# A change to a kernel

A Trainium2 kernel in raw Bass. Each change is traced through the code before it is run; then its result is given, and at the end why.

## The inputs

The reference program's inputs, by name, type and shape:

~~~text
x: float32 [100000, 128]
src: int32 [50000]
dst: int32 [50000]
edge_attr_16: float32 [50000, 16]
edge_weight: float32 [50000]
L0_gnn_lin_w: float32 [3, 128, 128]
L0_gnn_edge_w1: float32 [3, 16, 128]
L0_gnn_edge_b1: float32 [3, 128]
L0_gnn_edge_w2: float32 [3, 128, 128]
L0_gnn_edge_b2: float32 [3, 128]
L0_gnn_bias: float32 [3, 128]
L0_gnn_ln_w: float32 [3, 128]
L0_gnn_ln_b: float32 [3, 128]
L1_gnn_W: float32 [128, 128]
~~~

## The kernel

This version passes the check below. Parts that the changes do not touch are left out, as marked.

~~~python
import concourse.bass as bass
from concourse import mybir
from contextlib import ExitStack
N = 100000
E = 50000
D = 128
DE = 16
LAYERS = 3
P = 128
GT = 4
GROUPS = -(-E // (P * GT))
ITERS = GROUPS // 2
TILES = GROUPS * GT
EP = TILES * P
GE = GT * P
# ... lines 16 to 25 left out
class Count:
    def __init__(self, sem, per=1, credit=None):
        self.sem, self.per = sem, per
        self.credit = 2 * per if credit is None else credit
    def done(self, n, k=None):
        return n * self.per + (self.credit + (self.per if k is None else k))
    def free(self, n):
        return n * self.per + (self.credit - self.per)
def gnn(nc, t):
# ... lines 35 to 37 left out
    with ctx:
        def sb(name, shape, dt=f32):
            return ctx.enter_context(nc.sbuf_tensor(name, shape, dt))
        def ps(name):
            return ctx.enter_context(nc.psum_tensor(name, [P, GE], f32))
        def sem(name):
            return ctx.enter_context(nc.semaphore(name))
        ident = sb("ident", [P, P])
        lin_w = sb("lin_w", [P, LAYERS * D])
        edge_w2 = sb("edge_w2", [P, LAYERS * D])
        edge_w1 = sb("edge_w1", [DE + 1, LAYERS * D])
        out_w = sb("out_w", [P, D])
        ln_w = sb("ln_w", [P, LAYERS * D])
        ln_b = sb("ln_b", [P, LAYERS * D])
        last_bias = sb("last_bias", [P, D])
        carry = sb("carry", [3, LAYERS * D])
# ... lines 54 to 59 left out
        is_tail_b = sb("is_tail_b", [P, TILES])
# ... lines 61 to 68 left out
        tmp_b = sb("tmp_b", [P, TILES])
# ... lines 70 to 73 left out
        src_a = sb("src_a", [P, TILES], i32)
        dst_a = sb("dst_a", [P, TILES], i32)
# ... lines 76 to 83 stand in the diff
        own = sb("own", [P, 2 * TILES])
        src_row_idx = sb("src_row_idx", [P, TILES], i32)
# ... lines 86 to 88 left out
        before = sb("before", [P, GT * GE])
        dis_t = sb("dis_t", [TQ, GT * P])
        first_head = sb("first_head", [TQ, GT])
        first_idx = sb("first_idx", [TQ, GT], i32)
        first_v = sb("first_v", [TQ, GT * D])
# ... lines 94 to 99 stand in the diff
        stage_idx = sb("stage_idx", [P, 2 * GT], i32)
        stage_idx2 = sb("stage_idx2", [P, 2 * GT], i32)
        stage_idx3 = sb("stage_idx3", [P, 2 * GT], i32)
        stage_row = sb("stage_row", [P, 2 * 2 * GT])
        stage_cols = sb("stage_cols", [P, 2 * 4 * GT])
        gat = sb("gat", [P, 2 * GE])
        rows = sb("rows", [P, 2 * GE], i32)
        rows_src = sb("rows_src", [P, 2 * GE], i32)
        attr = sb("attr", [DE + 1, 2 * GE])
        rank3 = sb("rank3", [3, 2 * GE])
        eq = sb("eq", [P, 2 * GE])
        same_src = attr_s
        rT = sb("rT", [P, GE])
# ... lines 113 to 124 stand in the diff
            return psU[q][b % 2][0:rows, (b // 2) * P:(b // 2 + 1) * P]
        def dram(name, shape, dt=f32):
            return nc.dram_tensor(name, shape, dt, kind="Internal").ap()
        node_tab = dram("node_tab", (N, 2))
        attr_d = dram("attr_d", (DE + 1, EP))
# ... lines 130 to 135 left out
        credits_ = sem("credits_")
        loaded = sem("loaded")
        zeroed = sem("zeroed")
        v_zeroed = sem("v_zeroed")
        dve_step = sem("dve_step")
# ... lines 141 to 154 left out
        own_kept = Count(sem("own_kept"))
        x_in = [sem("x_in0"), sem("x_in1")]
        x_based = Count(sem("x_based"))
        base_out = [sem("base_out0"), sem("base_out1")]
        dup_rows = [sem("dup_rows0"), sem("dup_rows1")]
        dup_done = Count(sem("dup_done"))
        idx_ready = sem("idx_ready")
        staged = sem("staged")
        gathered = [sem("gathered0"), sem("gathered1")]
        xd_in = [sem("xd_in0"), sem("xd_in1")]
        x1_out = [sem("x1_out0"), sem("x1_out1")]
        rows_in = [sem("rows_in0"), sem("rows_in1")]
        stored = [sem("stored0"), sem("stored1")]
        var_ready = sem("var_ready")
        root_ready = sem("root_ready")
        sum_var = Count(sem("sum_var"))
        sum_root = Count(sem("sum_root"))
        row_var = Count(sem("row_var"))
        row_root = Count(sem("row_root"))
        normed = Count(sem("normed"))
        g_ready = Count(sem("g_ready"))
        T_done = Count(sem("T_done"))
        hT_ready = Count(sem("hT_ready"))
# ... lines 178 to 183 stand in the diff
        carried = Count(sem("carried"), GT)
        stat_done = Count(sem("stat_done"), GT)
        U_free = Count(sem("U_free"))
        y_ready = Count(sem("y_ready"))
        act_done = Count(sem("act_done"))
        h_ready = Count(sem("h_ready"))
        x1_ready = Count(sem("x1_ready"))
        zz_ready = Count(sem("zz_ready"))
        T2_done = Count(sem("T2_done"))
        zT_ready = Count(sem("zT_ready"))
        V_done = Count(sem("V_done"))
# ... lines 195 to 198 left out
        eqs_ready = Count(sem("eqs_ready"))
        M_done = Count(sem("M_done"))
        m_ready = Count(sem("m_ready"))
        C_done = Count(sem("C_done"))
        c_ready = Count(sem("c_ready"))
        def G(l, i, q):
            return i * 2 + (GROUPS * l + q)
        def cut(buf, q, b, w=P):
            return buf[:, (q * GT + b) * w:(q * GT + b + 1) * w]
        def part(buf, q, w=GE):
            return buf[:, q * w:(q + 1) * w]
        block = ctx.enter_context(nc.Block())
        @block.sync
        def _(sp):
            def load(dst, src):
                sp.dma_start(dst, src).then_inc(loaded, 16)
# ... lines 215 to 224 left out
            load(ew_a[:, :], t["ew_a"])
            load(before[:, :], t["before"])
            load(lin_w[:, :].rearrange("p (l d) -> p l d", l=LAYERS), t["lin_w"].rearrange("l p d -> p l d"))
            load(edge_w2[:, :].rearrange("p (l d) -> p l d", l=LAYERS), t["edge_w2"].rearrange("l p d -> p l d"))
            load(edge_w1[:, :].rearrange("p (l d) -> p l d", l=LAYERS), t["edge_w1"].rearrange("l p d -> p l d"))
# ... lines 230 to 235 stand in the diff
            sp.dma_start(attr_s[:, :], t["attr_t"].rearrange("j (c r) -> (j c) r", c=8)).then_inc(attr_loaded, 16)
            sp.wait_ge(zeroed, 1)
# ... lines 238 to 241 left out
            for l in range(2):
                sp.dma_start(h_tab[l][0:1, :], zeros[0:1, 0:D]).then_inc(stored[l], 16)
# ... lines 244 to 314 left out
        def _(pool):
            steps = [0]
            def hold(s, value):
                if isinstance(value, int):
                    pool.wait_ge(s, value)
                    return
                r = pool.to_reg(value)
                pool.wait_ge(credits_, 1)
                pool.wait_ge(s, r)
# ... lines 324 to 370 left out
            for l in range(LAYERS):
                last = l == LAYERS - 1
                if l:
                    for q in range(2):
                        pool.wait_ge(stored[q], 16 + 16 * ITERS * l)
# ... lines 376 to 381 left out
                def layer(i, first):
                    for q in range(2):
                        n = G(l, i, q)
                        at = i * (-2 * GT) + (GROUPS - 1 - q) * GT
                        hold(T_done.sem, T_done.free(n))
# ... lines 387 to 391 left out
                        pool.tensor_copy(part(stage_idx, q, GT), idx[:, bass.ds(at, GT)]).then_inc(staged, 1)
                        hold(staged, i * 2 + (steps[0] + q + 1))
                        for b in reversed(range(GT)):
                            pool.indirect_dma_start(
                                cut(gat, q, b), None, table[:, :],
                                bass.IndirectOffsetOnAxis(ap=cut(stage_idx, q, b, 1), axis=0),
                                bounds_check=bound, oob_is_err=False).then_inc(gathered[q], 16)
                        if last:
                            for b in range(GT):
                                pool.indirect_dma_start(
# ... lines 402 to 416 stand in the diff
                pool.wait_ge(x1_out[q], 16 * GT * ITERS)
            pool.wait_ge(v_zeroed, 16)
            for j in range(GT):
                pool.indirect_dma_start(
                    first_v[:, j * D:(j + 1) * D], None, v_tab[:, :],
                    bass.IndirectOffsetOnAxis(ap=first_idx[:, j:j + 1], axis=0),
                    bounds_check=tab_bound, oob_is_err=False).then_inc(firsts_in, 16)
            def add_messages(i, first):
                for q in range(2):
                    n = i * 2 + q
                    hold(c_ready.sem, c_ready.done(n))
                    if q or not first:
                        hold(added, n * (16 * GT))
                    pool.tensor_copy(part(stage_idx, 0, GT), add_idx[:, bass.ds(n * GT, GT)]).then_inc(staged, 1)
                    hold(staged, n + (steps[0] + 1))
                    for b in range(GT):
                        pool.indirect_dma_start(
                            out[:, :], bass.IndirectOffsetOnAxis(ap=cut(stage_idx, 0, b, 1), axis=0),
                            cut(ho, q, b), None, bounds_check=out_bound,
                            oob_is_err=True, compute_op=ALU.add).then_inc(added, 16)
            peeled(add_messages)
            pool.wait_ge(added, 16 * GT * GROUPS)
        @block.vector
        def _(dve):
            v = nc.vector
            chain = [0]
            def link(ins):
                chain[0] += 1
# ... lines 445 to 457 stand in the diff
            v.tensor_tensor(tmp_b[:, :], is_head_b[:, :], pos1, ALU.mult)
            link(v.scalar_tensor_tensor(tail_b[:, :], pos1, -FAR, is_tail_b[:, :], ALU.add, ALU.mult))
            link(v.tensor_scalar(tail_b[:, :], tail_b[:, :], FAR, None, ALU.add))
            v.tensor_tensor_scan(head_b[:, :], tmp_b[:, :], tmp_b[:, :], 0.0, ALU.max, ALU.max)
# ... lines 462 to 548 left out
            dve.wait_ge(dup_done.sem, dup_done.done(GROUPS - 1))
# ... lines 550 to 553 left out
            dve.wait_ge(own_kept.sem, own_kept.done(GROUPS - 1))
# ... lines 555 to 557 left out
            v.tensor_scalar(tmp_a[:, :], ow[:, :, 1], 1e-30, None, ALU.max).then_inc(var_ready, 1)
            dve.wait_ge(root_ready, 3)
            link(v.reciprocal(tmp_a[:, :], tmp_a[:, :]))
            link(v.tensor_tensor(cc[:, :, 3], tmp_a[:, :], earlier[:, :], ALU.mult))
            v.engine_nop().then_inc(idx_ready, 1)
# ... lines 563 to 653 stand in the diff
                    n = i * 2 + q
                    dve.wait_ge(m_ready.sem, m_ready.free(n))
                    v.tensor_copy(part(stage_cols, q, 4 * GT),
                                  cols_out[:, bass.ds(n * (4 * GT), 4 * GT)]).then_inc(dve_step, 1)
                    dve.wait_ge(dve_step, n + (start + 1))
                    dve.wait_ge(v_loaded[q], i * 48 + 48)
                    dve.wait_ge(C_done.sem, C_done.free(n))
# ... lines 661 to 668 left out
        def _(act):
            a = nc.scalar
            act.wait_ge(credits_, 1)
# ... lines 672 to 675 left out
            a.activation(sc[:, 2:3], mv[:, 1:2], ACT.Sqrt, bias=eps[:, :]).then_inc(root_ready, 1)
            with act.Fori(0, ITERS) as i:
                for q in range(2):
                    act.wait_ge(own_in[q], i * (16 * GT) + 16 * GT)
                    a.copy(own[:, bass.ds((i * 2 + q) * (2 * GT), 2 * GT)],
# ... lines 681 to 741 stand in the diff
                for q in range(2):
                    n = i * 2 + q
                    act.wait_ge(M_done.sem, M_done.done(n))
                    for b in range(GT):
                        c = (q * GT + b) * 4 + 3
                        ins = a.activation(z[:, b * P:(b + 1) * P], psZ[:, b * P:(b + 1) * P], ACT.Copy,
                                           scale=stage_cols[:, c:c + 1])
                    ins.then_inc(m_ready.sem, 1)
                    act.wait_ge(C_done.sem, C_done.done(n))
                    act.wait_ge(staged, n + 2 * ITERS * (2 + LAYERS))
                    a.copy(part(ho, q), psT[:, :]).then_inc(c_ready.sem, 1)
        @block.tensor
# ... lines 754 to 760 stand in the diff
            pe.wait_ge(seam_up, 2)
            T.matmul(psS[:, 2 * P:2 * P + 1], seam_row[0:1, 2 * P:3 * P], ident[0:1, 0:1], start=True, stop=True)
            T.matmul(psS[:, 2 * P + 1:2 * P + 2], seam_row[0:1, 3 * P:4 * P], ident[0:1, 0:1],
                     start=True, stop=True).then_inc(seam_down, 1)
            pe.wait_ge(turned_loaded, 16 * (GT + 1))
# ... lines 766 to 826 stand in the diff
                    pe.wait_ge(v_loaded[q], i * 48 + 48)
# ... lines 828 to 855 left out
    prev, after = np.concatenate([none, dst_p[:-1]]), np.concatenate([dst_p[1:], none])
# ... lines 857 to 859 left out
    before = (c[None, None, :] < (c.reshape(GT, P).T)[:, :, None]).astype(np.float32).reshape(P, GT * GE)
# ... lines 861 to 883 left out
~~~

## The check

Each version is built for the chip and then run in the instruction-level simulator with its race detector on. The run must end, and the outputs must be finite and agree with the reference within bounds. A version can fail by a data race, a semaphore race, a deadlock, NaN or inf, wrong values, a read of memory that it has not written, or a refusal by the build. The simulator fills memory that was never written with NaN and refuses most reads of bytes that still belong to an earlier tile.

## Change 1, to the kernel above

~~~diff
--- before.py
+++ after.py
@@ -76,8 +76,8 @@
         dst_a_prev = sb("dst_a_prev", [P, TILES], i32)
         dump_a = sb("dump_a", [P, TILES])
         ew_a = sb("ew_a", [P, TILES])
-        is_head_a = sb("is_head_a", [P, TILES])
-        tmp_a = sb("tmp_a", [P, TILES])
+        is_head_a = is_tail_b
+        tmp_a = tmp_b
         src_f = sb("src_f", [P, TILES])
         cols = sb("cols", [P, TILES * 4])
         cols_out = sb("cols_out", [P, TILES * 4])
@@ -94,6 +94,7 @@
         attr_s = sb("attr_s", [P, EP // 8])
         root_s = sb("root_s", [P, EP // 8])
         y, ho, x1, v_in, zz = (root_s[:, k * 2 * GE:(k + 1) * 2 * GE] for k in range(5))
+        zT = root_s[:, 10 * GE:11 * GE]
         xin = sb("xin", [P, 2 * CW])
         xout = sb("xout", [P, 2 * CW])
         base = sb("base", [P, D])
@@ -113,12 +114,18 @@
         hT = sb("hT", [P, GE])
         z = sb("z", [P, GE])
         xd = sb("xd", [P, 2 * GE])
+        z2 = sb("z2", [P, GE])
+        ln_cols = sb("ln_cols", [P, 2 * LAYERS])
         stats = sb("stats", [P, GT * 6])
+        rstats = sb("rstats", [P, GT * 6])
+        rmv = sb("rmv", [P, 2 * GT * 2])
+        rsc = sb("rsc", [P, 2 * GT * 2])
         mv = sb("mv", [P, 2 * GT * 2])
         sc = sb("sc", [P, 2 * GT * 2])
         eps = sb("eps", [P, 1])
         junk = root_s[:, 0:GT * GE]
         psT, psR, psZ = (ps(n) for n in ("psT", "psR", "psZ"))
+        psH = ps("psH")
         psS = psZ
         psU = [[ps("psU00"), ps("psU01")], [ps("psU10"), ps("psU11")]]
         def sums(q, b, rows=P):
@@ -178,6 +185,7 @@
         R_done = Count(sem("R_done"))
         rT_ready = Count(sem("rT_ready"))
         Z_done = Count(sem("Z_done"))
+        zr_ready = Count(sem("zr_ready"))
         z_ready = Count(sem("z_ready"))
         eq_ready = Count(sem("eq_ready"))
         U_done = Count(sem("U_done"), GT)
@@ -230,6 +238,9 @@
             load(out_w[:, :], t["out_w"])
             load(ln_w[:, :], t["ln_w"].rearrange("(o l) d -> o (l d)", o=1).broadcast_to([P, LAYERS * D]))
             load(ln_b[:, :], t["ln_b"].rearrange("(o l) d -> o (l d)", o=1).broadcast_to([P, LAYERS * D]))
+            with nc.allow_non_contiguous_dma(reason="six columns"):
+                load(ln_cols[:, 0:LAYERS], t["ln_w"].rearrange("l d -> d l"))
+                load(ln_cols[:, LAYERS:2 * LAYERS], t["ln_b"].rearrange("l d -> d l"))
             load(last_bias[:, :], t["bias"][LAYERS - 1:LAYERS, :].broadcast_to([P, D]))
             load(carry[1:2, :], t["bias"].rearrange("(o l) d -> o (l d)", o=1))
             load(carry[2:3, :], t["edge_b2"].rearrange("(o l) d -> o (l d)", o=1))
@@ -402,15 +413,18 @@
                                     cut(xd, q, b), None, t["x"][:, :],
                                     bass.IndirectOffsetOnAxis(ap=cut(stage_idx2, q, b, 1), axis=0),
                                     bounds_check=node_bound, oob_is_err=False).then_inc(xd_in[q], 16)
-                    if last:
-                        for q in range(2):
-                            hold(x1_ready.sem, x1_ready.done(i * 2 + q))
-                            for b in range(GT):
-                                pool.indirect_dma_start(
-                                    out[:, :], bass.IndirectOffsetOnAxis(ap=cut(stage_idx3, q, b, 1), axis=0),
-                                    cut(x1, q, b), None, bounds_check=node_bound,
-                                    oob_is_err=False).then_inc(x1_out[q], 16)
+                        if last and (q or not first):
+                            send_x1(*((i, 0) if q else (i - 1, 1)))
+                def send_x1(i, q):
+                    hold(x1_ready.sem, x1_ready.done(i * 2 + q))
+                    for b in range(GT):
+                        pool.indirect_dma_start(
+                            out[:, :], bass.IndirectOffsetOnAxis(ap=cut(stage_idx3, q, b, 1), axis=0),
+                            cut(x1, q, b), None, bounds_check=node_bound,
+                            oob_is_err=False).then_inc(x1_out[q], 16)
                 peeled(layer)
+                if last:
+                    send_x1(ITERS - 1, 1)
                 steps[0] += 2 * ITERS
             for q in range(2):
                 pool.wait_ge(stored[q], 16 + 16 * ITERS * LAYERS)
@@ -445,13 +459,13 @@
                 ins.then_inc(dve_step, 1)
                 dve.wait_ge(dve_step, chain[0])
             for c in (sum_var, sum_root, row_var, row_root, own_kept, x_based, dup_done, normed, g_ready, T_done, hT_ready, R_done, rT_ready,
-                      Z_done, z_ready, eq_ready, U_done, carried, stat_done, U_free, y_ready, act_done, h_ready,
+                      Z_done, zr_ready, z_ready, eq_ready, U_done, carried, stat_done, U_free, y_ready, act_done, h_ready,
                       x1_ready, zz_ready, T2_done, zT_ready, V_done, eqs_ready, M_done, m_ready, C_done,
                       c_ready):
                 dve.sem_inc(c.sem, c.credit)
             dve.sem_inc(credits_, 1)
             v.memset(eps[:, :], LN_EPS)
-            dve.wait_ge(loaded, 16 * 22)
+            dve.wait_ge(loaded, 16 * 24)
             pos1, tile0, tile1 = (pos_b[:, k * TILES:(k + 1) * TILES] for k in range(3))
             v.tensor_tensor(is_head_b[:, :], dst_b[:, :], dst_b_prev[:, :], ALU.not_equal)
             link(v.tensor_tensor(is_tail_b[:, :], dst_b[:, :], dst_b_next[:, :], ALU.not_equal))
@@ -563,91 +577,144 @@
             for l in range(LAYERS):
                 first, last = l == 0, l == LAYERS - 1
                 LW = slice(l * D, (l + 1) * D)
-                K = 6 if first or last else 3
-                start = chain[0]
-                with dve.Fori(0, ITERS) as i:
-                    for q in range(2):
-                        n = G(l, i, q)
-                        k = [0]
-                        def step(ins, alone=False):
-                            k[0] += 1
-                            ins.then_inc(dve_step, 1)
-                            value = i * (2 * K) + (start + q * K + k[0])
-                            if alone:
-                                value = dve.to_reg(value)
-                                dve.wait_ge(credits_, 1)
-                            dve.wait_ge(dve_step, value)
-                        def stc(c):
-                            return part(stage_cols, q, 4 * GT).rearrange("p (b k) -> p b k", k=4)[:, :, c]
-                        def col(buf, b, c, w):
-                            return buf[:, q * w * GT + b * w + c:q * w * GT + b * w + c + 1]
-                        m2 = part(mv, q, 2 * GT).rearrange("p (b k) -> p b k", k=2)
-                        s2 = part(sc, q, 2 * GT).rearrange("p (b k) -> p b k", k=2)
-                        dve.wait_ge(act_done.sem, act_done.free(n))
-                        step(v.tensor_copy(part(stage_cols, q, 4 * GT),
-                                           cols[:, bass.ds(i * (-8 * GT) + (GROUPS - 1 - q) * (4 * GT), 4 * GT)]))
-                        if first:
-                            dve.wait_ge(gathered[q], i * (16 * GT) + 16 * GT)
-                            for b in range(GT):
-                                ins = v.bn_stats(stats[:, 6 * b:6 * b + 6], cut(gat, q, b))
-                            step(ins, alone=True)
-                            for b in range(GT):
-                                ins = v.bn_aggr(m2[:, b, :], stats[:, 6 * b:6 * b + 6])
-                            ins.then_inc(row_var.sem, 1)
-                            dve.wait_ge(row_root.sem, row_root.done(n))
-                            step(v.reciprocal(s2[:, :, 0], s2[:, :, 0]))
-                            step(v.tensor_tensor(s2[:, :, 0], s2[:, :, 0], stc(3), ALU.mult))
-                            v.scalar_tensor_tensor(s2[:, :, 1], m2[:, :, 0], -1.0, s2[:, :, 0],
-                                                   ALU.mult, ALU.mult).then_inc(normed.sem, 1)
+                start, k = [chain[0]], [0]
+                K = (14, 8, 16)[l]
+                def step(ins, i, alone=False):
+                    k[0] += 1
+                    ins.then_inc(dve_step, 1)
+                    settle(dve_step, i * K + (start[0] + k[0]), alone)
+                def settle(s, value, alone=True):
+                    if alone and not isinstance(value, int):
+                        value = dve.to_reg(value)
+                        dve.wait_ge(credits_, 1)
+                    dve.wait_ge(s, value)
+                def mvs(q):
+                    return part(mv, q, 2 * GT).rearrange("p (b k) -> p b k", k=2)
+                def scs(q):
+                    return part(sc, q, 2 * GT).rearrange("p (b k) -> p b k", k=2)
+                def stc(q, c):
+                    return part(stage_cols, q, 4 * GT).rearrange("p (b k) -> p b k", k=4)[:, :, c]
+                def col(buf, q, b, c, w):
+                    at = (q * GT + b) * w + c
+                    return buf[:, at:at + 1]
+                def row_stats(buf, q, at, i):
+                    r = part(rmv, q, 2 * GT).rearrange("p (b k) -> p b k", k=2)
+                    for b in range(GT):
+                        ins = v.bn_stats(rstats[:, 6 * b:6 * b + 6], cut(buf, q, b))
+                    step(ins, i, alone=True)
+                    for b in range(GT):
+                        ins = v.bn_aggr(r[:, b, :], rstats[:, 6 * b:6 * b + 6])
+                    ins.then_inc(row_var.sem, 1)
+                def row_scales(q, at, done, extra, i):
+                    r = part(rmv, q, 2 * GT).rearrange("p (b k) -> p b k", k=2)
+                    s2 = part(rsc, q, 2 * GT).rearrange("p (b k) -> p b k", k=2)
+                    dve.wait_ge(row_root.sem, row_root.done(at))
+                    step(v.reciprocal(s2[:, :, 0], s2[:, :, 0]), i)
+                    if extra is not None:
+                        step(v.tensor_tensor(s2[:, :, 0], s2[:, :, 0], extra, ALU.mult), i)
+                    v.scalar_tensor_tensor(s2[:, :, 1], r[:, :, 0], -1.0, s2[:, :, 0],
+                                           ALU.mult, ALU.mult).then_inc(done.sem, 1)
+                def norm_stats(i, q, i0):
+                    dve.wait_ge(g_ready.sem, g_ready.free(G(l, i, q)))
+                    dve.wait_ge(gathered[q], i * (16 * GT) + 16 * GT)
+                    row_stats(gat, q, None, i0)
+                def norm_scales(i, q, i0):
+                    at = i * (-4 * 2 * GT) + (GROUPS - 1 - q) * (4 * GT)
+                    dis_src = cols[:, bass.ds(at, 4 * GT)].rearrange("p (b k) -> p b k", k=4)[:, :, 3]
+                    row_scales(q, G(l, i, q), normed, dis_src, i0)
+                def columns(i, q, i0):
+                    dve.wait_ge(act_done.sem, act_done.free(G(l, i, q)))
+                    step(v.tensor_copy(part(stage_cols, q, 4 * GT),
+                                       cols[:, bass.ds(i * (-8 * GT) + (GROUPS - 1 - q) * (4 * GT), 4 * GT)]), i0)
+                def equal(i, q, bs):
+                    n = G(l, i, q)
+                    if bs[0] == GT - 1:
                         dve.wait_ge(rows_in[q], i * 48 + (48 * (ITERS * l + 1)))
                         dve.wait_ge(U_done.sem, U_done.free(n))
-                        for b in range(GT):
-                            ins = v.tensor_scalar(cut(eq, q, b), cut(rows, q, b), col(stage_cols, b, 0, 4),
-                                                  None, ALU.is_equal)
+                    for b in bs:
+                        ins = v.tensor_scalar(cut(eq, q, b), cut(rows, q, b), col(stage_cols, q, b, 0, 4),
+                                              None, ALU.is_equal)
+                    if bs[-1] == 0:
                         ins.then_inc(eq_ready.sem, 1)
-                        if first:
-                            dve.wait_ge(g_ready.sem, g_ready.done(n))
-                        for s, b in enumerate(reversed(range(GT))):
-                            dve.wait_ge(U_done.sem, U_done.done(n, s + 1))
-                            v.tensor_copy(carry[0:1, LW], sums(q, b, 1)).then_inc(carried.sem, 1)
-                            ins = v.bn_stats(stats[:, 6 * b:6 * b + 6], sums(q, b))
-                            ins.then_inc(stat_done.sem, 1)
-                        all_stats = dve.to_reg(stat_done.done(n))
-                        dve.wait_ge(credits_, 1)
-                        dve.wait_ge(stat_done.sem, all_stats)
-                        for b in range(GT):
-                            ins = v.bn_aggr(m2[:, b, :], stats[:, 6 * b:6 * b + 6])
-                        step(ins)
-                        v.tensor_tensor(s2[:, :, 0], m2[:, :, 1], stc(2), ALU.mult).then_inc(sum_var.sem, 1)
-                        dve.wait_ge(sum_root.sem, sum_root.done(n))
-                        step(v.reciprocal(s2[:, :, 0], s2[:, :, 0]))
-                        v.tensor_tensor(s2[:, :, 0], s2[:, :, 0], stc(1), ALU.mult)
-                        for b in range(GT):
-                            ins = v.scalar_tensor_tensor(cut(y, q, b), sums(q, b),
-                                                         col(mv, b, 0, 2), ln_w[:, LW], ALU.subtract, ALU.mult)
-                        ins.then_inc(U_free.sem, 1)
-                        dve.wait_ge(U_free.sem, U_free.done(n))
-                        for b in range(GT):
-                            ins = v.scalar_tensor_tensor(cut(y, q, b), cut(y, q, b), col(sc, b, 0, 2),
-                                                         ln_b[:, LW], ALU.mult, ALU.add)
-                        ins.then_inc(y_ready.sem, 1)
-                        if last:
-                            m = i * 2 + q
-                            dve.wait_ge(h_ready.sem, h_ready.done(m))
-                            dve.wait_ge(xd_in[q], i * (16 * GT) + 16 * GT)
-                            step(v.tensor_tensor(part(x1, q), part(xd, q), part(y, q), ALU.add))
-                            for b in range(GT):
-                                ins = v.bn_stats(stats[:, 6 * b:6 * b + 6], cut(x1, q, b))
-                            step(ins, alone=True)
-                            for b in range(GT):
-                                ins = v.bn_aggr(m2[:, b, :], stats[:, 6 * b:6 * b + 6])
-                            ins.then_inc(row_var.sem, 1)
-                            dve.wait_ge(row_root.sem, row_root.done(m + GROUPS))
-                            step(v.reciprocal(s2[:, :, 0], s2[:, :, 0]))
-                            v.scalar_tensor_tensor(s2[:, :, 1], m2[:, :, 0], -1.0, s2[:, :, 0],
-                                                   ALU.mult, ALU.mult).then_inc(x1_ready.sem, 1)
-                        assert k[0] == K, (l, k[0])
-                chain[0] += K * 2 * ITERS
+                def join(i, q):
+                    n = G(l, i, q)
+                    dve.wait_ge(zr_ready.sem, zr_ready.done(G(l - 1, i, q)))
+                    for b in reversed(range(GT)):
+                        zb = z[:, b * P:(b + 1) * P]
+                        ins = v.scalar_tensor_tensor(z2[:, b * P:(b + 1) * P], psH[:, b * P:(b + 1) * P],
+                                                     col(stage_cols, q, b, 3, 4), zb, ALU.mult, ALU.add)
+                    ins.then_inc(z_ready.sem, 1)
+                def take(i, q, s):
+                    b = GT - 1 - s
+                    dve.wait_ge(U_done.sem, U_done.done(G(l, i, q), s + 1))
+                    v.tensor_copy(carry[0:1, LW], sums(q, b, 1)).then_inc(carried.sem, 1)
+                    v.bn_stats(stats[:, 6 * b:6 * b + 6], sums(q, b)).then_inc(stat_done.sem, 1)
+                def finish(i, q, i0):
+                    n = G(l, i, q)
+                    m2, s2 = mvs(q), scs(q)
+                    settle(stat_done.sem, stat_done.done(n))
+                    for b in range(GT):
+                        ins = v.bn_aggr(m2[:, b, :], stats[:, 6 * b:6 * b + 6])
+                    step(ins, i0)
+                    v.tensor_tensor(s2[:, :, 0], m2[:, :, 1], stc(q, 2), ALU.mult).then_inc(sum_var.sem, 1)
+                    dve.wait_ge(sum_root.sem, sum_root.done(n))
+                    step(v.reciprocal(s2[:, :, 0], s2[:, :, 0]), i0)
+                    step(v.tensor_tensor(s2[:, :, 0], s2[:, :, 0], stc(q, 1), ALU.mult), i0)
+                    if not last:
+                        v.scalar_tensor_tensor(s2[:, :, 1], m2[:, :, 0], -1.0, s2[:, :, 0],
+                                               ALU.mult, ALU.mult).then_inc(y_ready.sem, 1)
+                        return
+                    for b in range(GT):
+                        ins = v.scalar_tensor_tensor(cut(y, q, b), sums(q, b), col(mv, q, b, 0, 2),
+                                                     ln_w[:, LW], ALU.subtract, ALU.mult)
+                    ins.then_inc(U_free.sem, 1)
+                    dve.wait_ge(U_free.sem, U_free.done(i * 2 + q))
+                    for b in range(GT):
+                        ins = v.scalar_tensor_tensor(cut(y, q, b), cut(y, q, b), col(sc, q, b, 0, 2),
+                                                     ln_b[:, LW], ALU.mult, ALU.add)
+                    step(ins, i0)
+                    dve.wait_ge(xd_in[q], i * (16 * GT) + 16 * GT)
+                    dve.wait_ge(zz_ready.sem, zz_ready.free(i * 2 + q))
+                    step(v.scalar_tensor_tensor(part(x1, q), part(y, q), 0.0, part(xd, q), ALU.max, ALU.add), i0)
+                    row_stats(x1, q, None, i0)
+                    row_scales(q, i * 2 + (GROUPS + q), x1_ready, None, i0)
+                def one(i, q, more, more2):
+                    nx = (i, 1) if q == 0 else (i + 1, 0)
+                    if more:
+                        columns(*nx, i)
+                    take(i, q, 0)
+                    if more:
+                        equal(*nx, (3, 2))
+                    take(i, q, 1)
+                    if more:
+                        equal(*nx, (1, 0))
+                    if first and more2:
+                        norm_stats(i + 1, q, i)
+                    take(i, q, 2)
+                    if more and not first:
+                        join(*nx)
+                    take(i, q, 3)
+                    if first and more2:
+                        norm_scales(i + 1, q, i)
+                    finish(i, q, i)
+                if first:
+                    for q in range(2):
+                        norm_stats(0, q, 0)
+                        norm_scales(0, q, 0)
+                columns(0, 0, 0)
+                equal(0, 0, (3, 2, 1, 0))
+                if not first:
+                    join(0, 0)
+                start[0] += k[0]
+                k[0] = 0
+                with dve.Fori(0, ITERS - 1) as i:
+                    for q in range(2):
+                        one(i, q, True, True)
+                assert k[0] == K, (l, k[0])
+                k[0] = 0
+                one(ITERS - 1, 0, True, False)
+                one(ITERS - 1, 1, False, False)
+                chain[0] = start[0] + K * (ITERS - 1) + k[0]
             start = chain[0]
             with dve.Fori(0, ITERS) as i:
                 for q in range(2):
@@ -681,61 +748,115 @@
                            part(stage_row, q, 2 * GT)).then_inc(own_kept.sem, 1)
             act.wait_ge(var_ready, 3)
             a.activation(tmp_a[:, :], tmp_a[:, :], ACT.Sqrt).then_inc(root_ready, 1)
-            def roots(done, var, q):
-                s = part(sc, q, 2 * GT).rearrange("p (b k) -> p b k", k=2)[:, :, 0]
+            def roots(done, to, var, q):
+                s = part(to, q, 2 * GT).rearrange("p (b k) -> p b k", k=2)[:, :, 0]
                 a.activation(s, var, ACT.Sqrt, bias=eps[:, :]).then_inc(done.sem, 1)
+            def second(buf, q, c):
+                return part(buf, q, 2 * GT).rearrange("p (b k) -> p b k", k=2)[:, :, c]
             for l in range(LAYERS):
                 first, last = l == 0, l == LAYERS - 1
                 table = v_tab if last else h_tab[l]
-                with act.Fori(0, ITERS) as i:
+                def norm_root(i, q):
+                    act.wait_ge(row_var.sem, row_var.done(G(l, i, q)))
+                    roots(row_root, rsc, second(rmv, q, 1), q)
+                def norm(i, q):
+                    act.wait_ge(normed.sem, normed.done(G(l, i, q)))
+                    for b in range(GT):
+                        c = (q * GT + b) * 2
+                        ins = a.activation(cut(gat, q, b), cut(gat, q, b), ACT.Relu,
+                                           bias=rsc[:, c + 1:c + 2], scale=rsc[:, c:c + 1])
+                    ins.then_inc(g_ready.sem, 1)
+                def turned(i, q):
+                    act.wait_ge(T_done.sem, T_done.done(G(l, i, q)))
+                    if first:
+                        a.copy(hT[:, :], psT[:, :]).then_inc(hT_ready.sem, 1)
+                    else:
+                        a.activation(hT[:, :], psT[:, :], ACT.Relu, bias=ln_cols[:, LAYERS + l - 1:LAYERS + l],
+                                     scale=ln_cols[:, l - 1:l]).then_inc(hT_ready.sem, 1)
+                def mlp(i, q):
+                    act.wait_ge(R_done.sem, R_done.done(G(l, i, q)))
+                    a.activation(rT[:, :], psR[:, :], ACT.Relu).then_inc(rT_ready.sem, 1)
+                def keep_z(i, q):
+                    n = G(l, i, q)
+                    act.wait_ge(Z_done.sem, Z_done.done(n))
+                    if first:
+                        a.copy(z2[:, :], psZ[:, :]).then_inc(z_ready.sem, 1)
+                    else:
+                        act.wait_ge(z_ready.sem, z_ready.done(n) - 1)
+                        a.copy(z[:, :], psZ[:, :]).then_inc(zr_ready.sem, 1)
+                def store(i, q):
+                    act.wait_ge(act_done.sem, act_done.done(G(l, i, q)))
+                    act.dma_start(
+                        table[1:EP + 1, :].rearrange("(c p) d -> p c d", p=P)[
+                            :, bass.ds(i * (-2 * GT) + (GROUPS - 1 - q) * GT, GT), :],
+                        part(ho, q).rearrange("p (b d) -> p b d", b=GT)).then_inc(stored[q], 16)
+                def sum_roots(i, q):
+                    act.wait_ge(sum_var.sem, sum_var.done(G(l, i, q)))
+                    roots(sum_root, sc, second(sc, q, 0), q)
+                def keep_normed(i, q):
+                    act.wait_ge(y_ready.sem, y_ready.done(G(l, i, q)))
+                    act.wait_ge(stored[q], i * 16 + (16 + 16 * ITERS * l))
+                    for b in range(GT):
+                        c = (q * GT + b) * 2
+                        ins = a.activation(cut(ho, q, b), sums(q, b), ACT.Identity,
+                                           bias=sc[:, c + 1:c + 2], scale=sc[:, c:c + 1])
+                    ins.then_inc(act_done.sem, 1)
+                    store(i, q)
+                def x1_root(i, q):
+                    act.wait_ge(row_var.sem, row_var.done(i * 2 + (GROUPS + q)))
+                    roots(row_root, rsc, second(rmv, q, 1), q)
+                def x1_norm(i, q):
+                    act.wait_ge(x1_ready.sem, x1_ready.done(i * 2 + q))
+                    act.wait_ge(T2_done.sem, T2_done.done(i * 2 + q) - 1)
+                    for b in range(GT):
+                        c = (q * GT + b) * 2
+                        ins = a.activation(zz[:, b * P:(b + 1) * P], cut(x1, q, b), ACT.Relu,
+                                           bias=rsc[:, c + 1:c + 2], scale=rsc[:, c:c + 1])
+                    ins.then_inc(zz_ready.sem, 1)
+                def keep_v(i, q):
+                    m = i * 2 + q
+                    act.wait_ge(T2_done.sem, T2_done.done(m))
+                    a.copy(zT[:, :], psT[:, :]).then_inc(zT_ready.sem, 1)
+                    act.wait_ge(V_done.sem, V_done.done(m))
+                    act.wait_ge(stored[q], i * 16 + (16 + 16 * ITERS * l))
+                    a.copy(part(ho, q), psR[:, :]).then_inc(act_done.sem, 1)
+                    store(i, q)
+                def one(i, q, more, more2, back=True):
+                    nx = (i, 1) if q == 0 else (i + 1, 0)
+                    before = (i, 0) if q == 1 else (i - 1, 1)
+                    if last and back:
+                        keep_v(*before)
+                    if more:
+                        turned(*nx)
+                        mlp(*nx)
+                        if first and more2:
+                            norm_root(i + 1, q)
+                        keep_z(*nx)
+                    sum_roots(i, q)
+                    if not last:
+                        keep_normed(i, q)
+                    if first and more2:
+                        norm(i + 1, q)
+                    if last:
+                        x1_root(i, q)
+                        x1_norm(i, q)
+                if first:
                     for q in range(2):
-                        n = G(l, i, q)
-                        m = i * 2 + q
-                        if first:
-                            act.wait_ge(row_var.sem, row_var.done(n))
-                            roots(row_root, part(mv, q, 2 * GT).rearrange("p (b k) -> p b k", k=2)[:, :, 1], q)
-                            act.wait_ge(normed.sem, normed.done(n))
-                            for b in range(GT):
-                                c = (q * GT + b) * 2
-                                ins = a.activation(cut(gat, q, b), cut(gat, q, b), ACT.Relu,
-                                                   bias=sc[:, c + 1:c + 2], scale=sc[:, c:c + 1])
-                            ins.then_inc(g_ready.sem, 1)
-                        act.wait_ge(T_done.sem, T_done.done(n))
-                        a.copy(hT[:, :], psT[:, :]).then_inc(hT_ready.sem, 1)
-                        act.wait_ge(R_done.sem, R_done.done(n))
-                        a.activation(rT[:, :], psR[:, :], ACT.Relu).then_inc(rT_ready.sem, 1)
-                        act.wait_ge(Z_done.sem, Z_done.done(n))
-                        a.copy(z[:, :], psZ[:, :]).then_inc(z_ready.sem, 1)
-                        act.wait_ge(sum_var.sem, sum_var.done(n))
-                        roots(sum_root, part(sc, q, 2 * GT).rearrange("p (b k) -> p b k", k=2)[:, :, 0], q)
-                        act.wait_ge(y_ready.sem, y_ready.done(n))
-                        act.wait_ge(stored[q], i * 16 + (16 + 16 * ITERS * l))
-                        if not last:
-                            for b in range(GT):
-                                c = (q * GT + b) * 4
-                                ins = a.activation(cut(ho, q, b), cut(y, q, b), ACT.Relu,
-                                                   scale=stage_cols[:, c + 1:c + 2])
-                            ins.then_inc(act_done.sem, 1)
-                            act.wait_ge(act_done.sem, act_done.done(n))
-                        else:
-                            a.activation(part(y, q), part(y, q), ACT.Relu).then_inc(h_ready.sem, 1)
-                            act.wait_ge(row_var.sem, row_var.done(m + GROUPS))
-                            roots(row_root, part(mv, q, 2 * GT).rearrange("p (b k) -> p b k", k=2)[:, :, 1], q)
-                            act.wait_ge(x1_ready.sem, x1_ready.done(m))
-                            for b in range(GT):
-                                c = (q * GT + b) * 2
-                                ins = a.activation(zz[:, b * P:(b + 1) * P], cut(x1, q, b), ACT.Relu,
-                                                   bias=sc[:, c + 1:c + 2], scale=sc[:, c:c + 1])
-                            ins.then_inc(zz_ready.sem, 1)
-                            act.wait_ge(T2_done.sem, T2_done.done(m))
-                            a.copy(hT[:, :], psT[:, :]).then_inc(zT_ready.sem, 1)
-                            act.wait_ge(V_done.sem, V_done.done(m))
-                            a.copy(part(ho, q), psR[:, :]).then_inc(act_done.sem, 1)
-                            act.wait_ge(act_done.sem, act_done.done(n))
-                        act.dma_start(
-                            table[1:EP + 1, :].rearrange("(c p) d -> p c d", p=P)[
-                                :, bass.ds(i * (-2 * GT) + (GROUPS - 1 - q) * GT, GT), :],
-                            part(ho, q).rearrange("p (b d) -> p b d", b=GT)).then_inc(stored[q], 16)
+                        norm_root(0, q)
+                        norm(0, q)
+                turned(0, 0)
+                mlp(0, 0)
+                keep_z(0, 0)
+                if last:
+                    one(0, 0, True, True, back=False)
+                    one(0, 1, True, True)
+                with act.Fori(1 if last else 0, ITERS - 1) as i:
+                    for q in range(2):
+                        one(i, q, True, True)
+                one(ITERS - 1, 0, True, False)
+                one(ITERS - 1, 1, False, False)
+                if last:
+                    keep_v(ITERS - 1, 1)
             for q in range(2):
                 act.wait_ge(stored[q], 16 + 16 * ITERS * LAYERS)
             with act.Fori(0, ITERS) as i:
@@ -754,7 +875,7 @@
         def _(pe):
             T = nc.tensor
             pe.wait_ge(credits_, 1)
-            pe.wait_ge(loaded, 16 * 22)
+            pe.wait_ge(loaded, 16 * 24)
             pe.wait_ge(seam_up, 1)
             T.transpose(psS[0:1, 0:P], seam[:, 0:1], ident[:, :])
             T.transpose(psS[0:1, P:2 * P], seam[:, 1:2], ident[:, :]).then_inc(seam_flat, 1)
@@ -766,61 +887,111 @@
             for j in range(GT):
                 ins = T.transpose(psR[:, j * TQ:(j + 1) * TQ], dis_t[:, j * P:(j + 1) * P], ident[0:TQ, 0:TQ])
             ins.then_inc(dis_turned, 1)
+            pe.wait_ge(idx_ready, 1)
             for l in range(LAYERS):
                 first, last = l == 0, l == LAYERS - 1
                 LW = slice(l * D, (l + 1) * D)
-                if first:
-                    pe.wait_ge(idx_ready, 1)
-                with pe.Fori(0, ITERS) as i:
-                    for q in range(2):
-                        n = G(l, i, q)
-                        m = i * 2 + q
-                        if first:
-                            pe.wait_ge(g_ready.sem, g_ready.done(n))
-                        else:
-                            pe.wait_ge(gathered[q], i * (16 * GT) + (16 * GT * (ITERS * l + 1)))
-                        pe.wait_ge(hT_ready.sem, hT_ready.done(n) - 1)
-                        if last:
-                            pe.wait_ge(zT_ready.sem, zT_ready.done(m) - 1)
-                        for b in range(GT):
-                            ins = T.transpose(psT[:, b * P:(b + 1) * P], cut(gat, q, b), ident[:, :])
-                        ins.then_inc(T_done.sem, 1)
-                        pe.wait_ge(rows_in[q], i * 48 + (48 * (ITERS * l + 1)))
-                        pe.wait_ge(rT_ready.sem, rT_ready.done(n) - 1)
-                        if last:
-                            pe.wait_ge(act_done.sem, act_done.done(n) - 1)
-                        pe.wait_ge(credits_, 1)
-                        T.matmul(psR[:, :], edge_w1[:, LW], part(attr, q), start=True, stop=True).then_inc(R_done.sem, 1)
+                def turn(i, q):
+                    n = G(l, i, q)
+                    if first:
+                        pe.wait_ge(g_ready.sem, g_ready.done(n))
+                    else:
+                        pe.wait_ge(gathered[q], i * (16 * GT) + (16 * GT * (ITERS * l + 1)))
+                    pe.wait_ge(hT_ready.sem, hT_ready.done(n) - 1)
+                    for b in range(GT):
+                        ins = T.transpose(psT[:, b * P:(b + 1) * P], cut(gat, q, b), ident[:, :])
+                    ins.then_inc(T_done.sem, 1)
+                def mlp(i, q):
+                    n = G(l, i, q)
+                    pe.wait_ge(rT_ready.sem, rT_ready.done(n) - 1)
+                    rows = i * 48 + (48 * (ITERS * l + 1))
+                    rows = rows if isinstance(rows, int) else pe.to_reg(rows)
+                    pe.wait_ge(credits_, 1)
+                    pe.wait_ge(rows_in[q], rows)
+                    T.matmul(psR[:, :], edge_w1[:, LW], part(attr, q), start=True, stop=True).then_inc(R_done.sem, 1)
+                def per_edge(i, q, bs):
+                    n = G(l, i, q)
+                    if bs[0] == GT - 1:
                         pe.wait_ge(hT_ready.sem, hT_ready.done(n))
                         pe.wait_ge(rT_ready.sem, rT_ready.done(n))
                         pe.wait_ge(z_ready.sem, z_ready.done(n) - 1)
-                        for b in range(GT):
-                            zb = psZ[:, b * P:(b + 1) * P]
-                            T.matmul(zb, hT[:, b * P:(b + 1) * P], lin_w[:, LW], start=True, stop=False)
-                            ins = T.matmul(zb, rT[:, b * P:(b + 1) * P], edge_w2[:, LW], start=False, stop=True)
+                        if not first:
+                            pe.wait_ge(zr_ready.sem, zr_ready.done(G(l - 1, i, q)) - 1)
+                    for b in bs:
+                        zb = psZ[:, b * P:(b + 1) * P]
+                        hb = zb if first else psH[:, b * P:(b + 1) * P]
+                        T.matmul(hb, hT[:, b * P:(b + 1) * P], lin_w[:, LW], start=True, stop=not first)
+                        ins = T.matmul(zb, rT[:, b * P:(b + 1) * P], edge_w2[:, LW], start=not first, stop=True)
+                    if bs[-1] == 0:
                         ins.then_inc(Z_done.sem, 1)
+                def tile_sum(i, q, s):
+                    n, b = G(l, i, q), GT - 1 - s
+                    if s == 0:
                         pe.wait_ge(z_ready.sem, z_ready.done(n))
                         pe.wait_ge(eq_ready.sem, eq_ready.done(n))
-                        pe.wait_ge(U_free.sem, U_free.free(n))
-                        for s, b in enumerate(reversed(range(GT))):
-                            ub = sums(q, b)
-                            if s >= 2:
-                                pe.wait_ge(stat_done.sem, stat_done.done(n, s - 1))
-                            T.matmul(ub, cut(eq, q, b), z[:, b * P:(b + 1) * P], start=True, stop=False)
-                            pe.wait_ge(credits_, 1)
-                            pe.wait_ge(carried.sem, carried.done(n, s))
-                            T.matmul(ub, rank3[:, (q * GT + b) * P:(q * GT + b + 1) * P], carry[:, LW],
-                                     start=False, stop=True).then_inc(U_done.sem, 1)
                         if last:
-                            pe.wait_ge(zz_ready.sem, zz_ready.done(m))
-                            for b in range(GT):
-                                ins = T.transpose(psT[:, b * P:(b + 1) * P], zz[:, b * P:(b + 1) * P], ident[:, :])
-                            ins.then_inc(T2_done.sem, 1)
-                            pe.wait_ge(zT_ready.sem, zT_ready.done(m))
-                            for b in range(GT):
-                                ins = T.matmul(psR[:, b * P:(b + 1) * P], hT[:, b * P:(b + 1) * P], out_w[:, :],
-                                               start=True, stop=True)
-                            ins.then_inc(V_done.sem, 1)
+                            pe.wait_ge(U_free.sem, U_free.free(i * 2 + q))
+                        else:
+                            pe.wait_ge(act_done.sem, act_done.free(n))
+                    if s >= 2:
+                        pe.wait_ge(stat_done.sem, stat_done.done(n, s - 1))
+                    T.matmul(sums(q, b), cut(eq, q, b), z2[:, b * P:(b + 1) * P], start=True, stop=False)
+                def tile_carry(i, q, s):
+                    n, b = G(l, i, q), GT - 1 - s
+                    value = carried.done(n, s)
+                    value = value if isinstance(value, int) else pe.to_reg(value)
+                    pe.wait_ge(credits_, 1)
+                    pe.wait_ge(carried.sem, value)
+                    T.matmul(sums(q, b), rank3[:, (q * GT + b) * P:(q * GT + b + 1) * P], carry[:, LW],
+                             start=False, stop=True).then_inc(U_done.sem, 1)
+                def turn_x1(i, q):
+                    pe.wait_ge(zz_ready.sem, zz_ready.done(i * 2 + q))
+                    for b in range(GT):
+                        ins = T.transpose(psT[:, b * P:(b + 1) * P], zz[:, b * P:(b + 1) * P], ident[:, :])
+                    ins.then_inc(T2_done.sem, 1)
+                def make_v(i, q):
+                    pe.wait_ge(zT_ready.sem, zT_ready.done(i * 2 + q))
+                    for b in range(GT):
+                        ins = T.matmul(psR[:, b * P:(b + 1) * P], zT[:, b * P:(b + 1) * P], out_w[:, :],
+                                       start=True, stop=True)
+                    ins.then_inc(V_done.sem, 1)
+                def one(i, q, more, back=True):
+                    nx = (i, 1) if q == 0 else (i + 1, 0)
+                    before = (i, 0) if q == 1 else (i - 1, 1)
+                    tile_sum(i, q, 0)
+                    tile_carry(i, q, 0)
+                    tile_sum(i, q, 1)
+                    if last and back:
+                        turn_x1(*before)
+                        make_v(*before)
+                        pe.wait_ge(zT_ready.sem, zT_ready.done(before[0] * 2 + before[1]))
+                        pe.wait_ge(act_done.sem, act_done.done(G(l, *before)))
+                    if more:
+                        turn(*nx)
+                        mlp(*nx)
+                    tile_carry(i, q, 1)
+                    tile_sum(i, q, 2)
+                    if more:
+                        per_edge(*nx, (3, 2))
+                    tile_carry(i, q, 2)
+                    tile_sum(i, q, 3)
+                    if more:
+                        per_edge(*nx, (1, 0))
+                    tile_carry(i, q, 3)
+                turn(0, 0)
+                mlp(0, 0)
+                per_edge(0, 0, (3, 2, 1, 0))
+                if last:
+                    one(0, 0, True, back=False)
+                    one(0, 1, True)
+                with pe.Fori(1 if last else 0, ITERS - 1) as i:
+                    for q in range(2):
+                        one(i, q, True)
+                one(ITERS - 1, 0, True)
+                one(ITERS - 1, 1, False)
+                if last:
+                    turn_x1(ITERS - 1, 1)
+                    make_v(ITERS - 1, 1)
             with pe.Fori(0, ITERS) as i:
                 for q in range(2):
                     n = i * 2 + q
~~~

### Trace

1. The diff, hunk by hunk.
- `is_head_a`, `tmp_a` become names for `is_tail_b`, `tmp_b`.
- `zT` takes `root_s[:, 10*GE:11*GE]`.
- New SBUF `z2`, `ln_cols`, `rstats`, `rmv`, `rsc`; new PSUM bank `psH`; new semaphore `zr_ready`.
- Two loads of `ln_cols`; `loaded` goes from 22 to 24 DMAs.
- Pool: `send_x1` runs one group later.
- DVE, ACT and PE layers become software pipelines with prologue, loop and epilogue. Scaling by source degree and layer-norm weights move to the next layer's input.

2. Space. GE = 512, GROUPS = 98, ITERS = 49, TILES = 392, EP = 50176. `root_s` has 6272 columns and `zT` ends at 5632; the five older slices end at 5120. Two buffers of 1568 B go, and 2048 + 24 + 96 + 64 + 64 = 2296 B come, so SBUF shrinks. Visible PSUM is psT, psR, psZ, psH and four psU: exactly eight 2 KiB banks. It fits.

3. Aliases. `tmp_b` is read by the scan, and `tmp_a` is written by DVE at `var_ready`, much later in the same queue. The uses between (lines 462 to 548) are left out, so whether `is_tail_b` is needed after `is_head_a` is written cannot be read here. No printed line shows a conflict.

4. Counts. Default credit 2: `done(n)` = n+3, `free(n)` = n+1, meaning item n-2 is finished. `zr_ready` is in the credit list and is indexed by `G(l - 1, ...)`, from 0 at layer 1. `z_ready` gets 98 increments from ACT, then DVE's. The first DVE one follows `zr_ready` from ACT, after all of ACT's own, so the two producers are ordered.

5. `dve_step`. Per q in layer 0: columns 1, row_stats 1, row_scales 2, finish 3 = 7, so K = 14. Layer 1: 1 + 3 = 4, K = 8. Layer 2: 1 + 3 + y + x1 + row_stats + one reciprocal = 8, K = 16. The prologue of layer 0 adds 7 to `start[0]`. The loop runs i = 0..47; the epilogue uses 48*K + start + k; `chain[0]` ends at that sum. All agree.

6. Does the next group's z overwrite `z2` while PE reads it? In layer 0 ACT's `keep_z(nx)` waits `Z_done(nx)`, incremented by `per_edge(*nx, (1, 0))`, which PE issues after `tile_sum(i, q, 3)`. The tensor page says matmuls complete in program order, so the reads are over. In layers 1 and 2 `join` waits `zr_ready`, itself behind `Z_done`. `z` is guarded by `z_ready.done(n) - 1`.

7. psZ and psH. `per_edge` waits `z_ready.done(n) - 1`, plus `zr_ready` after layer 0. At layer 1, n = 98: z of 97 is kept, and `zr_ready` needs 2, its credit. With `start=not first` each product has its own bank and its own start; in layer 0 the pair is start, then accumulate. `join` reads one PSUM tensor, one SBUF tensor and a [P,1] column: legal.

8. psU. Order is sum0, carry0, sum1, carry1, sum2, carry2, sum3, carry3, over banks 1,1,0,0,1,1,0,0. No second start falls inside an open group of its bank. sum2 waits `stat_done.done(n, 1)` and sum3 waits for two, so DVE is not reading those banks. Reuse of q two groups later waits `act_done.free(n)`, or `U_free.free` in layer 2. `U_free` is now only incremented there, and m = 0, 1 pass on credit. Is layer 1's ACT read of psU finished then? Layer 2's gathers wait for all `stored`, each store waits `act_done`, and PE's `turn` waits the gather. Ordered.

9. psT and psR in layer 2. `turn_x1(before)` follows `per_edge(i,q)`, which waited `hT_ready` and `rT_ready`, so both banks have been evacuated. After `make_v` PE waits `zT_ready` and `act_done` of `before` ahead of `turn(nx)` and `mlp(nx)`. ACT's `keep_v` precedes `turned(nx)`, the same order. `zT` is rewritten only after T2 of the next group, past the previous `make_v` on PE.

10. Deadlock in layer 2? `columns(nx)` at group n needs `act_done(n-1)`. That needs `keep_v(n-1)`, then PE's V(n-1), which sits behind sum0, carry0, sum1 of n. Carry0 needs the four takes of n-1; sum0 needs z and eq of n, made during DVE's n-1. `zz_ready(n-1)` needs DVE's `finish(n-1)`. None needs DVE's group n. First trip: n = 196 needs `act_done(195)`, from layer 1. Last: `one(48,1)` handles V of (48,0), and the tail handles (48,1). No cycle.

11. Deadlock in layer 0? `norm_root(i+1,q)` needs DVE's `norm_stats`, after take 1, hence carry1, after `turn(nx)` and `mlp(nx)`. ACT's `turned` and `mlp` stand before `norm_root`. `turn((i+1,0))` needs `norm(i+1,0)`, at the end of ACT's `one(i,0)`. The gather for (i+1,q) needs T of (i,q), done earlier. `join` in later layers needs `per_edge` behind carry2 and sum3, which need only takes 0 and 1. It proceeds.

12. Pool. At (i,0) it sends x1(i-1,1), at (i,1) x1(i,0), and after the loop (48,1). `xd` for (i,1) is refilled after the wait for x1_ready(i-1,1), and for (i+1,0) after x1_ready(i,0): the reader is finished. The hold on `x1_out` before `x1` and `stage_idx3` are rewritten would lie in lines 387 to 391, left out; every send for the previous i of that q is issued by then.

13. Small buffers. `rsc` and `rmv` of a q: ACT's `norm` of n-2 is covered by `g_ready.free(n)`; in layer 2 `zz_ready.free` covers `x1_norm`. `sc` is covered by `columns` waiting `act_done.free`. `row_root` for x1 starts at 98, after layer 0's 98. `stage_cols` no longer has an ACT reader in the layers.

14. Values. The table now holds (sum - mean)*scale; `turned` applies relu with ln columns of l-1, on partitions that are features. The zero row becomes relu(ln_b), not zero. Does that leak? `join` multiplies by column 3, which is `ALU.mult` with `earlier`, the same factor that layer 0 used on its gathered rows. If `earlier` is the mask that sent the index to row 0, the product is zero; its definition is left out, but layer 0's use fits. The removed factor column 1 is the node's own degree scale, replaced by column 3 at the source. x1 = max(y,0) + xd equals relu then add.

15. Loads: two new increments of `loaded` match 384 on DVE and PE. ACT reads `ln_cols` only after PE's `T_done`, which follows PE's wait. `h_ready` loses its increment and its only printed wait together.

16. No printed line gives a fault. The riskiest new access is the DVE write of `z2` under PE's sums, closed by `zr_ready` behind `Z_done`; the unseen alias uses and the meaning of `earlier` are the remaining doubt. The forecast is that the version passes.

Verdict before the run: it passes the check (chance of passing: 73 in 100).

### Result

The version passed the check.

## Why change 1 passed

A near version deadlocked:

~~~text
DeadlockException: Deadlock detected!
simulate(): machine quiescent with 41 timeline(s) still parked — deadlock:
  core 0 I-1450: parked on SemWait { wait: SyncWait { sync_type: semaphore, id: 156, ant_name: Some("zr_ready"), wait_mode: sem_ge_imm, wait_value: Some(101), wait_reg: None }, receive_overhead_ns: 7 }
  core 0 I-2324: parked on SemWait { wait: SyncWait { sync_type: semaphore, id: 155, ant_name: Some("Z_done"), wait_mode: sem_ge_imm, wait_value: Some(101), wait_reg: None }, receive_overhead_ns: 4 }
[cut]
~~~

From that version to this one:

~~~diff
--- before.py
+++ after.py
@@ -639,5 +639,5 @@
                 def join(i, q):
                     n = G(l, i, q)
-                    dve.wait_ge(zr_ready.sem, zr_ready.done(n))
+                    dve.wait_ge(zr_ready.sem, zr_ready.done(G(l - 1, i, q)))
                     for b in reversed(range(GT)):
                         zb = z[:, b * P:(b + 1) * P]
@@ -669,5 +669,5 @@
                                                      ln_w[:, LW], ALU.subtract, ALU.mult)
                     ins.then_inc(U_free.sem, 1)
-                    dve.wait_ge(U_free.sem, U_free.done(n))
+                    dve.wait_ge(U_free.sem, U_free.done(i * 2 + q))
                     for b in range(GT):
                         ins = v.scalar_tensor_tensor(cut(y, q, b), cut(y, q, b), col(sc, q, b, 0, 2),
@@ -917,5 +917,5 @@
                         pe.wait_ge(z_ready.sem, z_ready.done(n) - 1)
                         if not first:
-                            pe.wait_ge(zr_ready.sem, zr_ready.done(n) - 1)
+                            pe.wait_ge(zr_ready.sem, zr_ready.done(G(l - 1, i, q)) - 1)
                     for b in bs:
                         zb = psZ[:, b * P:(b + 1) * P]
@@ -931,5 +931,5 @@
                         pe.wait_ge(eq_ready.sem, eq_ready.done(n))
                         if last:
-                            pe.wait_ge(U_free.sem, U_free.free(n))
+                            pe.wait_ge(U_free.sem, U_free.free(i * 2 + q))
                         else:
                             pe.wait_ge(act_done.sem, act_done.free(n))
~~~

A semaphore's wait value must count its real increments from zero. That rule comes from the code: `done(n)` is n + 3 and `free(n)` n + 1, with credit 2.

`zr_ready` is incremented only by `keep_z` in layers 1 and 2, since layer 0 takes the `z2` branch. `U_free` is incremented only in layer 2. The passing version therefore indexes the first by `G(l - 1, i, q)` and the second by `i * 2 + q`. At layer 1's first group PE needs `zr_ready` at 2, the credit, and DVE needs 3, met by ACT's first `keep_z`.

The near version used `n`, which is 98 there. DVE's `join` asked for 101; I-1450, parked on `zr_ready` at 101, is likely that wait. PE's `per_edge` asked for 100 against a credit of 2, so it likely stopped before layer 1's first `Z_done`. I-2324, parked on `Z_done` at 101, is `done(98)`, likely ACT's `keep_z`. ACT would supply `zr_ready` only after that, so nothing moves.

The `U_free` lines hold the same miscount: at n = 196 PE would need 197 against 2 and DVE 199 against 3. That is not run, since the machine stopped in layer 1.

On a chip. No chip run of this version is shown, and a pass in the simulator leaves that open.

The trace in hindsight. Steps 4 and 7 decided it: `zr_ready` counted from 0 at layer 1, with PE's first wait equal to the credit of 2. Step 8 did the same for `U_free`, whose first two waits are 1 and 2. Recounted, K of 14, 8 and 16, the 2296 B of new SBUF, the eight banks and the bank order 1,1,0,0,1,1,0,0 hold.

Step 16 ranked the `z2` overwrite as the riskiest; the near version broke on the count instead. Steps 3 and 12 rested partly on left-out lines, and step 14 on a guess about `earlier`. For the inputs run, the pass settles that the aliases, the `x1` hold and the zero-row handling do not break the check.

To carry over. When a change adds a counted semaphore, or confines one's increments to some layers, count the increments made before each first wait, and check that the index starts at zero where they start rather than at the global group number.
